# A change to a kernel

A Trainium2 kernel in Tile. Each change is traced through the code before it is run; then its result is given, and at the end why.

## The inputs

From the reference program:

~~~python
kernel_name = 'mk_perceiver_d1_seqx_r2_65d88d'
~~~

The reference program's inputs, by name, type and shape:

~~~text
x: float32 [1, 512, 512]
ctx_1024: float32 [1, 8192, 512]
L0_xattn_Wq: float32 [512, 1024]
L0_xattn_bq: float32 [1024]
L0_xattn_Wk: float32 [512, 1024]
L0_xattn_bk: float32 [1024]
L0_xattn_Wv: float32 [512, 1024]
L0_xattn_bv: float32 [1024]
L0_xattn_Wo: float32 [1024, 512]
L0_xattn_bo: float32 [512]
L0_attn_norm1_w: float32 [512]
L0_attn_norm2_w: float32 [512]
L0_attn_in_proj_w: float32 [2048, 512]
L0_attn_conv_w: float32 [1024, 1, 4]
L0_attn_conv_b: float32 [1024]
L0_attn_x_proj_w: float32 [64, 1024]
L0_attn_dt_proj_w: float32 [1024, 32]
L0_attn_dt_proj_b: float32 [1024]
L0_attn_A_log: float32 [1024, 16]
L0_attn_D: float32 [1024]
L0_attn_out_proj_w: float32 [512, 1024]
L0_attn_w1: float32 [2048, 512]
L0_attn_w3: float32 [2048, 512]
L0_attn_w2: float32 [512, 2048]
L0_ffn_router_w: float32 [16, 512]
L0_ffn_gate_up_w: float32 [16, 512, 1024]
L0_ffn_down_w: float32 [16, 512, 512]
L0_ffn_shared_gate_w: float32 [1024, 512]
L0_ffn_shared_up_w: float32 [1024, 512]
L0_ffn_shared_down_w: float32 [512, 1024]
~~~

## The kernel

This version passes the check below. Parts that the changes do not touch are left out, as marked.

~~~python
from contextlib import ExitStack
import concourse.bass as bass
import concourse.tile as tile
from concourse import mybir
from concourse.masks import make_identity
from concourse._compat import with_exitstack
F16 = mybir.dt.float16
F32 = mybir.dt.float32
AF = mybir.ActivationFunctionType
ALU = mybir.AluOpType
AX = mybir.AxisListType
PSUM = bass.MemoryType.PSUM
DRAM = bass.MemoryType.DRAM
P = 128
NQ = 512
DM = 512
NC4 = DM // P
NPAIR = 8
CH = 512
NCH = 8192 // CH
NT = CH // P
WS = 16.0
WF = 64.0
# ... lines 24 to 29 stand in the diff
    const = ctx.enter_context(tc.tile_pool(name="const", bufs=1))
    scr = ctx.enter_context(tc.tile_pool(name="scr", bufs=1, space=DRAM))
    ident = const.tile([P, P], F32, name="ident")
    make_identity(nc, ident)
    x_sb = const.tile([P, 4, DM], F32, name="x_sb")
    oT = const.tile([P, 2, NPAIR, NQ], F16, name="oT", tag="big16")
# ... lines 36 to 44 stand in the diff
    }
    y_d = scr.tile([(16 + NOV) * P, DM], F32, name="y_d")
    xd_d = scr.tile([(16 + NOV) * P, 2 * DM], F16, name="xd_d")
    def norm_stats(pool, src, tag):
        st = pool.tile([P, 4, 6], F32, name=f"st_{tag}", tag="st")
        mv = pool.tile([P, 4, 2], F32, name=f"mv_{tag}", tag="mv")
        for i in range(4):
            nc.vector.bn_stats(st[:, i, :], src[:, i, :])
            nc.vector.bn_aggr(mv[:, i, :], st[:, i, :])
        return mv
    def layernorm(pool, dst, src, tag, eps=1e-5):
        mv = norm_stats(pool, src, tag)
        rs = pool.tile([P, 4], F32, name=f"rs_{tag}", tag="rs")
        nc.vector.tensor_scalar(rs, mv[:, :, 1], eps, None, ALU.add)
        nc.scalar.activation(rs, rs, AF.Sqrt)
        nc.vector.reciprocal(rs, rs)
        for i in range(4):
            nc.vector.tensor_scalar(
                dst[:, i, :], src[:, i, :], mv[:, i, 0:1], rs[:, i : i + 1], ALU.subtract, ALU.mult
            )
    def rmsnorm(pool, dst, src, tag, eps=1e-6):
        mv = norm_stats(pool, src, tag)
        ms = pool.tile([P, 4], F32, name=f"ms_{tag}", tag="ms")
        nc.vector.tensor_mul(ms, mv[:, :, 0], mv[:, :, 0])
        nc.vector.tensor_add(ms, ms, mv[:, :, 1])
        nc.vector.tensor_scalar(ms, ms, eps, None, ALU.add)
        nc.scalar.activation(ms, ms, AF.Sqrt)
        nc.vector.reciprocal(ms, ms)
        for i in range(4):
            nc.vector.tensor_scalar(dst[:, i, :], src[:, i, :], ms[:, i : i + 1], None, ALU.mult)
    def transpose_split(psp, tag, src, hi, lo, scale=None, full=None):
        for d in range(NC4):
            pt = psp.tile([P, NQ], F32, name=f"pt_{tag}", tag=tag)
            for i in range(4):
                nc.tensor.transpose(pt[:, i * P : (i + 1) * P], src[:, i, d * P : (d + 1) * P], ident)
            if scale is None:
                nc.scalar.copy(hi[:, d, :], pt)
                nc.vector.tensor_tensor(lo[:, d, :], pt, hi[:, d, :], ALU.subtract)
                if full is not None:
                    nc.scalar.copy(full[:, d, :], pt)
            else:
                sc = scale[:, d : d + 1]
                nc.scalar.activation(hi[:, d, :], pt, AF.Copy, scale=sc)
                nc.vector.scalar_tensor_tensor(lo[:, d, :], pt, sc, hi[:, d, :], ALU.mult, ALU.subtract)
    def split_dve(hi, lo, src):
        nc.vector.tensor_copy(hi, src)
        nc.vector.tensor_tensor(lo, src, hi, ALU.subtract)
    nc.scalar.preload_act_table_set("natural_log_exp_and_others")
    late, attn = ExitStack(), ExitStack()
# ... lines 94 to 122 stand in the diff
    bq_sb = sb1.tile([P, NPAIR], F32, name="bq_sb")
    bk_sb = sb1.tile([P, NPAIR], F32, name="bk_sb")
    bv_sb = L.tile([P, NPAIR], F32, name="bv_sb")
    nc.sync.dma_start(bq_sb, a["bq"])
# ... lines 127 to 144 stand in the diff
        nc.sync.dma_start(bo_bc, a["bo"].to_broadcast((P, DM)))
        for i in range(4):
            nc.gpsimd.tensor_tensor(x_sb[:, i, :], x_sb[:, i, :], bo_bc, ALU.add)
    def mm3(ps, wh, wl, xh, xl, n, start=True, stop=True):
        for i in range(n):
# ... lines 150 to 171 stand in the diff
            u = sb3.tile([P, 2, 2, CH], F16, name="ctxc", tag="phl" if c % 2 else "ctxc", bufs=4)
            t.append(u)
            f = sb2.tile([P, 2, CH], F32, name="cf", tag="p32", bufs=4)
            nc.sync.dma_start(f, a["ctx"][c][:, j : j + 2])
            if j:
                nc.vector.tensor_copy(u[:, 0], f)
            else:
                nc.scalar.copy(u[:, 0], f)
            nc.vector.tensor_tensor(u[:, 1], f, u[:, 0], ALU.subtract)
            nc.sync.dma_start(ctx_d[c][:, j // 2], u)
        return t
    def ctx_load(c):
        t = []
        for j in range(2):
            u = sb3.tile([P, 2, 2, CH], F16, name="ctxc", tag="ctxc", bufs=4)
            nc.sync.dma_start(u, ctx_d[c][:, j])
            t.append(u)
        return t
    def kproj_units(p, c, ct, w, ks):
        wh, wl = w
        ps = ps_j.tile([P, CH], F32, name="psk", tag="pj")
        for i in range(NC4):
            nc.tensor.matmul(ps, lhsT=wh[:, i, :], rhs=ct[i // 2][:, 0, i % 2, :], start=i == 0, stop=False)
# ... lines 195 to 216 stand in the diff
            sl = slice((2 * j + t) * P, (2 * j + t + 1) * P)
            for i in range(NC4):
                nc.tensor.matmul(ps[:, t, :], lhsT=ct[i // 2][:, 0, i % 2, sl], rhs=wh[:, i, :], start=i == 0, stop=False)
# ... lines 220 to 257 stand in the diff
            nc.sync.dma_start(
# ... lines 259 to 376 stand in the diff
                    u = next(side[0], None)
# ... lines 378 to 459 stand in the diff
        for k in range(16 + NOV):
            nc.sync.dma_start(xd_d[k * P : (k + 1) * P, :], zero)
            if k >= 16 + MOV:
                nc.sync.dma_start(y_d[k * P : (k + 1) * P, :], zero.bitcast(F32))
            if k % 4 == 3 or k == 15 + NOV:
                yield
        for name in mlp_d:
            for i, dst in enumerate(mlp_d[name]):
                f = sb2.tile([P, 1024], F32, name="mpf", tag="wst", bufs=1)
                nc.sync.dma_start(f, a[name][:, i])
                yield
                for h in range(2):
                    sl = slice(h * 512, h * 512 + 512)
                    hl = sb2.tile([P, 2, 512], F16, name="mph", tag="t2k", bufs=2)
                    nc.vector.tensor_scalar(hl[:, 0], f[:, sl], WF, None, ALU.mult)
                    nc.vector.scalar_tensor_tensor(hl[:, 1], f[:, sl], WF, hl[:, 0], ALU.mult, ALU.subtract)
                    nc.sync.dma_start(dst[:, :, sl], hl)
# ... lines 477 to 550 stand in the diff
    for _ in tl:
        pass
def tail(tc, a, out, const, scr, ident, x_sb, mlp_d, oT, y_d, xd_d, psums):
    nc = tc.nc
    IW = 1.0 / WF
    H = 256
    I32 = mybir.dt.int32
    U32 = mybir.dt.uint32
    ps_s, ps_o, ps_j = psums
    oTh, oTl = oT[:, 0], oT[:, 1]
    es, M = ExitStack(), ExitStack()
    def pool(st, name, side):
        return st.enter_context(tc.tile_pool(name=name, bufs=1, side=side, reuse_waits="tile"))
    T, F = pool(es, "T", "left"), pool(es, "F", "left")
    m1, m2 = pool(M, "m1", "left"), pool(M, "m2", "left")
    def acc(i):
        if i < 3:
            return ps_s.tile([P, DM], F32, name=f"acc{i}", tag="pss")
        return ps_o.tile([P, DM], F32, name="acc3", tag="po")
    def lnexp():
        tc.keep_in_program_order(nc.scalar.preload_act_table_set("natural_log_exp_and_others"))
    def rsqrt(out_, t, n, tag):
        nc.scalar.activation(out_, t, AF.Ln)
        nc.scalar.activation(out_, out_, AF.Exp, scale=-0.5)
        w = T.tile([P, n], F32, name=f"nw_{tag}", tag=f"nwt{n}", bufs=2)
        nc.vector.tensor_mul(w, out_, out_)
        nc.vector.tensor_mul(w, w, t)
        nc.vector.tensor_scalar(w, w, -0.5, 1.5, ALU.mult, ALU.add)
        nc.vector.tensor_mul(out_, out_, w)
    def stats(src, n, tag):
        st = T.tile([P, n, 6], F32, name=f"st_{tag}", tag=f"st{n}", bufs=2)
        mv = T.tile([P, n, 2], F32, name=f"mv_{tag}", tag=f"mv{n}", bufs=2)
        for i in range(n):
            nc.vector.bn_stats(st[:, i, :], src[:, i, :])
            nc.vector.bn_aggr(mv[:, i, :], st[:, i, :])
        return mv
    def small(n, name):
        return T.tile([P, n], F32, name=name, tag=f"sm{n}", bufs=6)
    def transposeT(src, hi, lo, scale=None):
        for dd in (0, 2):
            pt = ps_j.tile([P, 2, H], F32, name="pt", tag="pj")
            for d in range(2):
                for i in range(2):
                    nc.tensor.transpose(
                        pt[:, d, i * P : (i + 1) * P], src[:, i, (dd + d) * P : (dd + d + 1) * P], ident
                    )
            if scale is None:
                nc.scalar.copy(hi[:, dd : dd + 2, :], pt)
                nc.vector.tensor_tensor(lo[:, dd : dd + 2, :], pt, hi[:, dd : dd + 2, :], ALU.subtract)
            else:
                for d in range(2):
                    sc = scale[:, dd + d : dd + d + 1]
                    nc.scalar.activation(hi[:, dd + d, :], pt[:, d], AF.Copy, scale=sc)
                    nc.vector.scalar_tensor_tensor(
                        lo[:, dd + d, :], pt[:, d], sc, hi[:, dd + d, :], ALU.mult, ALU.subtract
                    )
    def mm_block(ps, w, j, xh, xl, first=True):
        wr = w.rearrange("p x (b d m) -> p x b d m", b=2, d=NC4)
        for i in range(NC4):
            nc.tensor.matmul(ps, lhsT=wr[:, 0, j, i, :], rhs=xh[:, i, :], start=i == 0, stop=False)
            nc.tensor.matmul(ps, lhsT=wr[:, 0, j, i, :], rhs=xl[:, i, :], start=False, stop=False)
            nc.tensor.matmul(ps, lhsT=wr[:, 1, j, i, :], rhs=xh[:, i, :], start=False, stop=i == NC4 - 1)
    def mm_down(ps, xh, xl, w, j, start, stop):
        wh, wl = w[:, 0, j * 512 : j * 512 + 512], w[:, 1, j * 512 : j * 512 + 512]
        nc.tensor.matmul(ps, lhsT=xh, rhs=wh, start=start, stop=False)
        nc.tensor.matmul(ps, lhsT=xh, rhs=wl, start=False, stop=False)
        nc.tensor.matmul(ps, lhsT=xl, rhs=wh, start=False, stop=stop)
    nw = T.tile([P, 2, NC4], F32, name="nw")
    nc.sync.dma_start(nw[:, 0], a["nw1"])
    nc.sync.dma_start(nw[:, 1], a["nw2"])
# ... lines 621 to 626 left out
    nc.scalar.activation(Av, Av, AF.Exp)
    nc.vector.tensor_scalar(Av, Av, -1.0, None, ALU.mult)
# ... lines 629 to 633 left out
    nc.scalar.activation(xpw[:, 0], xpf, AF.Copy, scale=WF)
    nc.vector.scalar_tensor_tensor(xpw[:, 1], xpf, WF, xpw[:, 0], ALU.mult, ALU.subtract)
# ... lines 636 to 640 left out
    for h in range(2):
        sl = slice(h * 512, h * 512 + 512)
        dtf = m2.tile([32, 512], F32, name="dtf", tag="w2k", bufs=5)
        nc.sync.dma_start(dtf, a["dtw"][:, sl])
        nc.scalar.activation(dtw[0:32, sl], dtf, AF.Copy, scale=WF)
        nc.vector.scalar_tensor_tensor(dtw[64:96, sl], dtf, WF, dtw[0:32, sl], ALU.mult, ALU.subtract)
        dbf = m2.tile([1, 512], F32, name="dbf", tag="w2k", bufs=5)
        nc.sync.dma_start(dbf, a["dtb"][:, sl])
        dbh = m2.tile([1, 2, 512], F16, name="dbh", tag="w2k", bufs=5)
        nc.scalar.activation(dbh[:, 0], dbf, AF.Copy, scale=WF)
        nc.vector.scalar_tensor_tensor(dbh[:, 1], dbf, WF, dbh[:, 0], ALU.mult, ALU.subtract)
        nc.sync.dma_start(dtw[96:97, sl], dbh[:, 0])
        nc.sync.dma_start(dtw[97:98, sl], dbh[:, 1])
    nc.scalar.copy(dtw[32:64], dtw[0:32])
    u_sb = T.tile([P, 4, DM], F32, name="u_sb")
# ... lines 656 to 660 left out
    bc_d = [scr.tile([32, H], F32, name=f"bc_d{s}") for s in range(2)]
    def wload(n, i):
        w = F.tile([P, 2, 1024], F16, name="wpm", tag="wpm", bufs=5)
        nc.sync.dma_start(w, mlp_d[n][i])
# ... lines 665 to 667 left out
    def prep(s):
        ts_ = slice(2 * s, 2 * s + 2)
        cols = slice(s * H, s * H + H)
        mv = stats(x_sb[:, ts_, :], 2, f"l1{s}")
        v1, r1, v2, r2 = (small(2, f"{n}{s}") for n in ("v1", "r1", "v2", "r2"))
        nc.vector.tensor_scalar(v1, mv[:, :, 1], 1e-5, None, ALU.add)
# ... lines 674 to 676 left out
        nc.vector.tensor_scalar(v2, v2, 1e-6, None, ALU.add)
        rsqrt(r2, v2, 2, f"b{s}")
        nc.vector.tensor_mul(r2, r2, r1)
        h = F.tile([P, 2, DM], F32, name="h", tag="h", bufs=1)
        for i in range(2):
            nc.vector.tensor_scalar(
                h[:, i], x_sb[:, 2 * s + i], mv[:, i, 0:1], r2[:, i : i + 1], ALU.subtract, ALU.mult
            )
        for i in range(2):
            nc.vector.tensor_scalar(
                u_sb[:, 2 * s + i], x_sb[:, 2 * s + i], mv[:, i, 0:1], r1[:, i : i + 1], ALU.subtract, ALU.mult
            )
        hp = m2.tile([P, 2, NC4, H], F16, name="hT", bufs=2)
        hT[s] = hp
        transposeT(h, hp[:, 0], hp[:, 1], scale=nw[:, 0])
        yield
        xs = m2.tile([P, 2, 8, H], F16, name="xs")
        xcs = []
        def silu_split(s, i, src):
            for j in range(2):
                e = 2 * i + j
                nc.scalar.activation(xin[s][:, e], src[:, j], AF.Silu, bias=cb[:, e : e + 1])
                nc.scalar.activation(xs[:, 0, e, :], src[:, j], AF.Silu, bias=cb[:, e : e + 1])
            es_ = slice(2 * i, 2 * i + 2)
            nc.vector.tensor_tensor(xs[:, 1, es_, :], xin[s][:, es_], xs[:, 0, es_, :], ALU.subtract)
        for i in range(4):
            wi = wload("inp", i)
            ps = ps_j.tile([P, 2, H], F32, name="pxz", tag="pj")
            for j in range(2):
                mm_block(ps[:, j, :], wi, j, hp[:, 0], hp[:, 1])
# ... lines 707 to 748 left out
        nc.scalar.activation(xd, psd, AF.Copy, scale=IW)
# ... lines 750 to 758 left out
        for nq in range(4):
# ... lines 760 to 764 left out
    def delta(s, q):
# ... lines 766 to 771 left out
        rl = w2("rl")
        nc.scalar.activation(ex, pd, AF.Abs, scale=IW)
        nc.scalar.activation(rl, pd, AF.Relu, scale=IW)
        nc.scalar.activation(ex, ex, AF.Exp, scale=-1.0)
# ... lines 776 to 788 left out
        nc.scalar.activation(zs, pz, AF.Silu, scale=IW)
# ... lines 790 to 792 left out
    def scan(s, b):
        q, j = b // 2, b % 2
        if j == 0:
            dlu[s, q].append(ps_s.tile([P, 2, H], F32, name="py", tag="pss"))
        dl, du, zs, py = dlu[s, q]
        for nq in range(4):
# ... lines 799 to 818 left out
        dl, du, zs, py = dlu.pop((s, q))
# ... lines 820 to 823 left out
    def outproj(s, yT, h2, fill=None):
        wout = [wload("outp", i) for i in range(4)]
        for i in range(2):
            px = ps_j.tile([P, DM], F32, name="px", tag="pj")
            for k in range(8):
                sl = slice(i * P, (i + 1) * P)
# ... lines 830 to 833 left out
        ms, rr = small(2, f"ms{s}"), small(2, f"rr{s}")
# ... lines 835 to 845 left out
    def ffn(s, h2, names, pm):
        nf = len(mlp_d[names[0]])
        for f2 in range(nf):
            wg, wu, wd = (wload(n, f2) for n in names)
            pg = ps_j.tile([P, 2, H], F32, name="pg", tag="pj")
            pu = ps_j.tile([P, 2, H], F32, name="pu", tag="pj")
# ... lines 852 to 855 left out
            g = F2.tile([P, 2, H], F32, name="g32", bufs=2)
            nc.scalar.activation(g, pg, AF.Silu, scale=IW)
            nc.vector.scalar_tensor_tensor(g, pu, IW, g, ALU.mult, ALU.mult)
            gg = F2.tile([P, 2, 2, H], F16, name="gg", bufs=2)
# ... lines 860 to 862 left out
            for i in range(2):
                sl = slice(i * P, (i + 1) * P)
# ... lines 865 to 876 left out
    def ln2(s, xT, fill=lambda: None):
# ... lines 878 to 890 left out
        pl = ps_j.tile([P, 2, 16], F32, name="plg", tag="pj")
        for i in range(2):
            sl = slice(i * P, (i + 1) * P)
# ... lines 894 to 903 left out
        return F2.tile([P, 2, NC4, H], F16, name="h2", bufs=2)
    def wo_proj(s):
        w = [wload("Wo", i) for i in range(4)]
        for i in range(2 * s, 2 * s + 2):
            px = ps_j.tile([P, DM], F32, name="pwo", tag="pj")
            sl = slice(i * P, (i + 1) * P)
# ... lines 910 to 913 left out
    for _ in wo_proj(0):
        yield False
    for _ in prep(0):
# ... lines 917 to 919 left out
    F2, m3 = pool(es, "F2", "right"), pool(M, "m3", "right")
# ... lines 921 to 929 left out
    for _ in wo_proj(1):
# ... lines 931 to 936 left out
    for i, (s, q) in enumerate(seq):
# ... lines 938 to 942 left out
        if (s, q) == (1, 0):
            outproj(0, yTs[-1], h2s[0])
            ml = ffn(0, h2s[0], MLP, [acc(3), acc(3)])
            yTs.append(m3.tile([P, 2, 8, H], F16, name="yT", bufs=2))
# ... lines 947 to 961 left out
    for _ in ml:
# ... lines 963 to 974 left out
                    w = F.tile([P, 2, 1024], F16, name="wpm", tag="wpm", bufs=5)
# ... lines 976 to 1000 left out
    for _ in mlp1:
# ... lines 1002 to 1008 left out
    mx = G.tile([P, 4, 8], F32, name="mx8")
# ... lines 1010 to 1061 left out
    ct = G.tile([P, NOV, 16], F32, name="ct")
# ... lines 1063 to 1080 left out
    def moe_in(k):
        xd = g2.tile([P, 2, NC4, P], F16, name="xd", bufs=3)
        nc.sync.dma_start(xd, xd_d[k * P : (k + 1) * P, :].rearrange("t (x d m) -> t x d m", x=2, d=NC4))
        pt = ps_j.tile([P, 2, NC4, P], F16, name="pxd", tag="pj")
# ... lines 1085 to 1090 left out
    def moe_up(xk, ws, mid):
        pg = ps_j.tile([P, 512], F32, name="pmg", tag="pj")
        pu = ps_j.tile([P, 512], F32, name="pmu", tag="pj")
# ... lines 1094 to 1103 left out
        nc.scalar.activation(g, pg, AF.Silu, scale=IW)
        nc.vector.scalar_tensor_tensor(g, pu, IW, g, ALU.mult, ALU.mult)
        gg = F2.tile([P, 2, 512], F16, name="mgg", tag="gg", bufs=2)
# ... lines 1107 to 1109 left out
    def moe_turn(gg):
        pt = ps_j.tile([P, 2, NC4, P], F16, name="pmt", tag="pj")
# ... lines 1112 to 1118 left out
        py = acc(k % 4)
# ... lines 1120 to 1127 left out
        nc.scalar.activation(yo, py, AF.Copy, scale=IW)
# ... lines 1129 to 1143 left out
    for _ in rs0:
        pass
    for _ in ffn(1, xT1, RS, [acc(3), acc(3)]):
# ... lines 1147 to 1223 left out
~~~

## The check

Each version is built for the chip and then run in the instruction-level simulator with its race detector on. The run must end, and the outputs must be finite and agree with the reference within bounds. A version can fail by a data race, a semaphore race, a deadlock, NaN or inf, wrong values, a read of memory that it has not written, or a refusal by the build. The simulator fills memory that was never written with NaN and refuses most reads of bytes that still belong to an earlier tile. Tile gives a tile its slot at its first write; tiles of one tag take their slots in the order in which the code first writes them, while other ready work may be reordered; a deadlock over slots is found when the kernel is built.

## Change 1, to the kernel above

~~~diff
--- before.py
+++ after.py
@@ -24,6 +24,11 @@
 PSHIFT = 6.93
 NOV, MOV = 7, 2
 VW = 130
+NPASS = NPAIR // 2
+NDC = NCH // 2
+HQ = NQ // 2
+NSTEP = 32
+PASSN = 16 * (4 * 2592 + 8 * 406) + 2 * 2592 + 600
 @with_exitstack
 def perceiver_layer(ctx: ExitStack, tc: tile.TileContext, a: dict, out: bass.AP):
     nc = tc.nc
@@ -36,9 +41,10 @@
     oTh, oTl = oT[:, 0], oT[:, 1]
     ctx_d = [scr.tile([P, 2, 2, 2, CH], F16, name=f"ctx_d{c}") for c in range(NCH)]
     v_d = [
-        [scr.tile([P, NT, 4, VW], F16, name=f"v_d{g}_{c}") for c in range(NCH)]
-        for g in range(4)
+        [scr.tile([P, 2 * NT, 4, VW], F16, name=f"v_d{g}_{c}") for c in range(NDC)]
+        for g in range(NPASS)
     ]
+    k_d = [[scr.tile([P, 2, 2 * CH], F16, name=f"k_d{p}_{c}") for c in range(NDC)] for p in range(NPAIR)]
     mlp_d = {
         n: [scr.tile([P, 2, 1024], F16, name=f"{n}_d{i}") for i in range(k)]
         for n, k in (("inp", 8), ("outp", 4), ("w1", 8), ("w3", 8), ("w2", 8), ("rsg", 4), ("rsu", 4), ("rsd", 4), ("Wo", 4))
@@ -94,29 +100,27 @@
     def R(es, name, bufs):
         return es.enter_context(tc.tile_pool(name=name, bufs=bufs, side="right", reuse_waits="tile"))
     ps_s = ctx.enter_context(tc.tile_pool(name="ps_s", bufs=3, space=PSUM))
-    ps_o = ctx.enter_context(tc.tile_pool(name="ps_o", bufs=2, space=PSUM))
-    ps_j = ctx.enter_context(tc.tile_pool(name="ps_j", bufs=3, space=PSUM))
+    ps_o = ctx.enter_context(tc.tile_pool(name="ps_o", bufs=1, space=PSUM))
+    ps_j = ctx.enter_context(tc.tile_pool(name="ps_j", bufs=4, space=PSUM))
     L = R(late, "late", 1)
     sb1 = R(attn, "a1", 1)
     sb2 = R(attn, "a2", 2)
     sb3 = R(attn, "a3", 3)
-    NK = NCH + 4
-    last = [((NPAIR - 1) * NCH + c) % NK for c in range(NCH)]
-    ktiles = [(L if i in last else sb1).tile([P, 2, CH], F16, name=f"k{i}") for i in range(NK)]
     NB = 3
     btiles = []
     for i in range(NB):
-        b = L.tile([P, 2, CH], F16, name=f"kb{i}")
+        b = L.tile([P, 2, 2 * CH], F16, name=f"kb{i}")
         nc.gpsimd.memset(b[64:128], 0.0)
         nc.gpsimd.memset(b[64:65], WS * 8.0)
         btiles.append(b)
+    NQT = 4
     qlms = []
-    qhhs = [(L if i == (NPAIR - 1) % 3 else sb1).tile([P, 2, NQ], F16, name=f"qhh{i}") for i in range(3)]
-    for i in range(3):
-        t = (L if i == (NPAIR - 1) % 3 else sb1).tile([P, 2, NQ], F16, name=f"qlm{i}")
+    qhhs = [(L if i == (NPAIR - 1) % NQT else sb1).tile([P, 2, NQ], F16, name=f"qhh{i}") for i in range(NQT)]
+    for i in range(NQT):
+        t = (L if i == (NPAIR - 1) % NQT else sb1).tile([P, 2, NQ], F16, name=f"qlm{i}")
         nc.gpsimd.memset(t[64:128], 0.0)
         qlms.append(t)
-    vss = [sb1.tile([P, 2, 4, VW], F16, name=f"vs{i}") for i in range(2)]
+    vss = [sb1.tile([P, 2, 4, VW], F16, name=f"vs{i}") for i in range(3)]
     for t in vss:
         nc.gpsimd.memset(t[:, :, :, 128:129], WS)
         nc.gpsimd.memset(t[:, :, :, 129:130], 0.0)
@@ -127,18 +131,18 @@
     nc.sync.dma_start(bk_sb, a["bk"])
     nc.sync.dma_start(bv_sb, a["bv"])
     nc.vector.tensor_scalar(bk_sb, bk_sb, WS, None, ALU.mult)
-    def load_w(src, n, tag, stage=("wst", 1)):
+    def load_w(src, n, tag, stage=("wst", 1), bufs=2):
         st = sb2.tile([P, NC4, n], F32, name=f"wst_{tag}", tag=stage[0], bufs=stage[1])
         nc.sync.dma_start(st, src)
-        hi = sb2.tile([P, NC4, n], F16, name=f"wh_{tag}", tag=f"wh{tag}")
-        lo = sb2.tile([P, NC4, n], F16, name=f"wl_{tag}", tag=f"wl{tag}")
+        hi = sb2.tile([P, NC4, n], F16, name=f"wh_{tag}", tag=f"wh{tag}", bufs=bufs)
+        lo = sb2.tile([P, NC4, n], F16, name=f"wl_{tag}", tag=f"wl{tag}", bufs=bufs)
         nc.scalar.activation(hi, st, AF.Copy, scale=WS)
         nc.vector.scalar_tensor_tensor(lo, st, WS, hi, ALU.mult, ALU.subtract)
         return hi, lo
     xTh = sb1.tile([P, NC4, NQ], F16, name="xTh")
     xTl = sb1.tile([P, NC4, NQ], F16, name="xTl")
     def first_norm():
-        xn = sb2.tile([P, 4, DM], F32, name="xn", tag="runm", bufs=1)
+        xn = sb2.tile([P, 4, DM], F32, name="xn", tag="runm0", bufs=1)
         layernorm(sb1, xn, x_sb, "ln0")
         transpose_split(ps_j, "pj", xn, xTh, xTl)
         bo_bc = sb2.tile([P, DM], F32, name="bo_bc", tag="t2k", bufs=2)
@@ -150,22 +154,25 @@
             nc.tensor.matmul(ps, lhsT=wh(i), rhs=xh(i), start=start and i == 0, stop=False)
             nc.tensor.matmul(ps, lhsT=wh(i), rhs=xl(i), start=False, stop=False)
             nc.tensor.matmul(ps, lhsT=wl(i), rhs=xh(i), start=False, stop=stop and i == n - 1)
-    def qproj(p, w=None):
-        wh, wl = w or load_w(a["Wq"][p], P, "q")
+    state = [dict() for _ in range(NPAIR)]
+    def qproj(p, w):
+        wh, wl = w
         ps = ps_j.tile([P, NQ], F32, name=f"psq{p}", tag="pj")
         mm3(ps, lambda i: wh[:, i, :], lambda i: wl[:, i, :], lambda i: xTh[:, i, :], lambda i: xTl[:, i, :], NC4)
         q32 = sb2.tile([P, NQ], F32, name="q32", tag="t2k", bufs=2)
         nc.scalar.activation(q32, ps, AF.Identity, bias=bq_sb[:, p : p + 1], scale=1.0 / WS)
-        hl = sb2.tile([P, 2, NQ], F16, name="qhl", tag="t2k", bufs=2)
-        split_dve(hl[:, 0, :], hl[:, 1, :], q32)
-        qhh = qhhs[p % 3]
-        qlm = qlms[p % 3]
+        qh = sb2.tile([P, NQ], F16, name="qh", bufs=4)
+        ql = sb2.tile([P, NQ], F16, name="ql", tag="t2k", bufs=2)
+        split_dve(qh, ql, q32)
+        qhh = qhhs[p % NQT]
+        qlm = qlms[p % NQT]
         for hh in range(2):
             s = slice(hh * 64, hh * 64 + 64)
-            nc.sync.dma_start(qhh[0:64, hh, :], hl[s, 0, :])
-            nc.sync.dma_start(qhh[64:128, hh, :], hl[s, 0, :])
-            nc.sync.dma_start(qlm[0:64, hh, :], hl[s, 1, :])
-        return qhh, qlm
+            nc.sync.dma_start(qhh[0:64, hh, :], qh[s])
+            nc.sync.dma_start(qhh[64:128, hh, :], qh[s])
+            nc.sync.dma_start(qlm[0:64, hh, :], ql[s])
+        state[p]["q"] = qhh, qlm
+        return qh
     def ctx_first(c):
         t = []
         for j in (0, 2):
@@ -195,22 +202,19 @@
             nc.tensor.matmul(ps, lhsT=wh[:, i, :], rhs=ct[i // 2][:, 1, i % 2, :], start=False, stop=False)
             nc.tensor.matmul(ps, lhsT=wl[:, i, :], rhs=ct[i // 2][:, 0, i % 2, :], start=False, stop=i == NC4 - 1)
             if i < NC4 - 1:
-                yield 3
-        hl = sb3.tile([P, 2, CH], F16, name="khl", bufs=2)
+                yield 648
+        hl = sb3.tile([P, 2, CH], F16, name="khl", bufs=5)
         bk = bk_sb[:, p : p + 1]
         nc.scalar.activation(hl[:, 0, :], ps, AF.Identity, bias=bk)
         nc.vector.scalar_tensor_tensor(hl[:, 1, :], ps, bk, hl[:, 0, :], ALU.add, ALU.subtract)
-        k = ktiles[(p * NCH + c) % NK]
-        for hh in range(2):
-            s = slice(hh * 64, hh * 64 + 64)
-            nc.sync.dma_start(k[0:64, hh, :], hl[s, 0, :])
-            nc.sync.dma_start(k[64:128, hh, :], hl[s, 1, :])
-        ks[c] = k
-        yield 3
+        cs = (c % 2) * CH
+        nc.sync.dma_start(k_d[p][c // 2][:, :, cs : cs + CH], hl)
+        ks[c] = hl
+        yield 648
     vcount = [0]
     def vproj_units(g, c, ct, w, j):
         wh, wl = w
-        vs = vss[vcount[0] % 2]
+        vs = vss[vcount[0] % 3]
         vcount[0] += 1
         ps = ps_j.tile([P, 2, 256], F32, name="psv", tag="pj")
         for t in range(2):
@@ -220,38 +224,46 @@
                 nc.tensor.matmul(ps[:, t, :], lhsT=ct[i // 2][:, 0, i % 2, sl], rhs=wl[:, i, :], start=False, stop=False)
                 nc.tensor.matmul(ps[:, t, :], lhsT=ct[i // 2][:, 1, i % 2, sl], rhs=wh[:, i, :], start=False, stop=i == NC4 - 1)
                 if i == 1 or (i == 3 and t == 0):
-                    yield 3
+                    yield 648
         pv = ps.rearrange("p t (h d) -> p t h d", d=64)
         nc.scalar.copy(vs[:, :, :, 64:128], pv)
         nc.vector.tensor_tensor(vs[:, :, :, 0:64], pv, vs[:, :, :, 64:128], ALU.subtract)
-        nc.sync.dma_start(v_d[g][c][:, 2 * j : 2 * j + 2], vs)
-        yield 3
-    def smax_units(p, c, qhh, ks, runm):
-        k = ks[c]
-        for hh in range(2):
-            sf = sb3.tile([P, 4, CH], F16, name="sf", bufs=2)
-            for qt in range(4):
-                ps = ps_j.tile([P, CH], F32, name="psx", tag="pj")
-                nc.tensor.matmul(ps, lhsT=qhh[:, hh, qt * P : (qt + 1) * P], rhs=k[:, hh, :], start=True, stop=True)
-                nc.scalar.activation(sf[:, qt, :], ps, AF.Copy, scale=1.0 / (8.0 * WS))
-                if qt < 3:
-                    yield 1
-            r = runm[:, hh * 4 : hh * 4 + 4, :]
+        tt = (c % 2) * NT + 2 * j
+        nc.sync.dma_start(v_d[g][c // 2][:, tt : tt + 2], vs)
+        yield 648
+    def smax_units(c, qh, kh, runm, wide):
+        for q2 in range(2):
+            sf = sb3.tile([P, 2, 2, CH], F16, name="sf", bufs=2)
+            pss = []
+            for qi in range(2):
+                qt = 2 * q2 + qi
+                for hh in range(2):
+                    s = slice(hh * 64, hh * 64 + 64)
+                    ps = (ps_s if wide and qi else ps_j).tile([P, CH], F32, name="psx", tag="pss" if wide and qi else "pj")
+                    nc.tensor.matmul(ps, lhsT=qh[s, qt * P : (qt + 1) * P], rhs=kh[s, 0, :], start=True, stop=True)
+                    pss.append((sf[:, qi, hh, :], ps))
+                if wide and not qi:
+                    continue
+                for dst, ps in pss:
+                    nc.scalar.activation(dst, ps, AF.Copy, scale=1.0 / (8.0 * WS))
+                pss = []
+                if not qi:
+                    yield 406
+            r = runm[:, 2 * q2 : 2 * q2 + 2]
             if c == 0:
                 nc.vector.tensor_copy(r, sf)
             else:
                 nc.vector.tensor_tensor(r, r, sf, ALU.max)
-            yield 1
-    def maxrow_units(p, runm, qlm):
-        m = sb2.tile([P, 8], F32, name="mx")
-        for hh in range(2):
-            r = runm[:, hh * 4 : hh * 4 + 4, :]
-            for w in (256, 128):
-                nc.vector.tensor_tensor(r[:, :, 0:w], r[:, :, 0:w], r[:, :, w : 2 * w], ALU.max)
-            nc.vector.tensor_reduce(m[:, hh * 4 : hh * 4 + 4], r[:, :, 0:128], axis=AX.X, op=ALU.max)
+            yield 626 if wide else 406
+    def maxrow_units(p, runm):
+        qlm = state[p]["q"][1]
+        m = sb2.tile([P, 2, 4], F32, name="mx")
+        for w in (256, 128):
+            nc.vector.tensor_tensor(runm[:, :, :, 0:w], runm[:, :, :, 0:w], runm[:, :, :, w : 2 * w], ALU.max)
+        nc.vector.tensor_reduce(m.rearrange("p h q -> p q h"), runm[:, :, :, 0:128], axis=AX.X, op=ALU.max)
         yield 0
         pt = ps_j.tile([P, P], F32, name="ptm", tag="pj")
-        nc.tensor.transpose(pt[0:8, :], m, ident)
+        nc.tensor.transpose(pt[0:8, :], m.rearrange("p h q -> p (h q)"), ident)
         r = sb2.tile([8, P], F16, name="mrow")
         nc.scalar.activation(r, pt[0:8, :], AF.Copy, bias=PSHIFT, scale=-1.0)
         for hh in range(2):
@@ -259,118 +271,82 @@
                 qlm[64:65, hh, :].rearrange("o (a b) -> o a b", b=P), r[hh * 4 : hh * 4 + 4, :]
             )
         state[p]["ready"] = True
-        yield 0
+        yield 300
     bcount = [0]
-    def main_load(p, c, ks):
-        g, pp = p // 2, p % 2
+    def main_load(p, c):
         b = btiles[bcount[0] % NB]
         bcount[0] += 1
-        nc.sync.dma_start(b[0:64], ks[c][0:64])
-        v = L.tile([P, NT, 2, VW], F16, name="v", bufs=3)
-        nc.sync.dma_start(v, v_d[g][c][:, :, 2 * pp : 2 * pp + 2])
-        return b, v
-    def scores(n, st):
-        c, t = (n % NSTEP) // NT, n % NT
-        b, v = st["bv"][c]
-        k, qhh, qlm = st["ks"][c], st["q"][0], st["q"][1]
-        sl = slice(t * P, (t + 1) * P)
+        kd = k_d[p][c].rearrange("(h d) x n -> d x h n", h=2)
+        k = L.tile([P, 2, 2 * CH], F16, name="k", bufs=3)
+        nc.sync.dma_start(k[0:64], kd[:, 0])
+        nc.sync.dma_start(k[64:128], kd[:, 1])
+        nc.sync.dma_start(b[0:64], kd[:, 0])
+        v = L.tile([P, 2 * NT, 2, VW], F16, name="v", bufs=3)
+        nc.sync.dma_start(v, v_d[p // 2][c][:, :, 2 * (p % 2) : 2 * (p % 2) + 2])
+        return k, b, v
+    def scores(u, m, ld, sp):
+        p, h = u
+        k, b, v = ld
+        qhh, qlm = state[p]["q"]
+        qs = slice(h * HQ, (h + 1) * HQ)
         pss = []
-        for hh in range(2):
-            ps = ps_s.tile([P, NQ], F32, name="pss", tag="pss")
+        for i in range(2):
+            t = (m % 4) * 2 + i
+            sl = slice(t * P, (t + 1) * P)
+            ps = ps_s.tile([P, 2, HQ], F32, name="pss", tag="pss")
             pss.append(ps)
-            nc.tensor.matmul(ps, lhsT=k[:, hh, sl], rhs=qhh[:, hh, :], start=True, stop=False)
-            nc.tensor.matmul(ps, lhsT=b[:, hh, sl], rhs=qlm[:, hh, :], start=False, stop=True)
-        p32 = sb2.tile([P, 2, NQ], F32, name="p32", tag="p32", bufs=4)
-        phl = sb3.tile([P, 2, 2, NQ], F16, name="phl", tag="phl", bufs=4)
+            for hh in range(2):
+                nc.tensor.matmul(ps[:, hh], lhsT=k[:, hh, sl], rhs=qhh[:, hh, qs], start=True, stop=False)
+                nc.tensor.matmul(ps[:, hh], lhsT=b[:, hh, sl], rhs=qlm[:, hh, qs], start=False, stop=True)
+        p32 = sp[0].tile([P, 2, 2, HQ], F32, name="p32", tag="p32", bufs=sp[2])
+        phl = sp[1].tile([P, 2, 2, 2, HQ], F16, name="phl", tag="phl", bufs=4)
         ph, pl = phl[:, 0], phl[:, 1]
         sc = 1.0 / (8.0 * WS)
-        cast = n % 2 == 1
-        for hh in range(2):
-            nc.scalar.activation(p32[:, hh], pss[hh], AF.Exp, scale=sc)
+        cast = m % 2 == 1
+        for i in range(2):
+            nc.scalar.activation(p32[:, i], pss[i], AF.Exp, scale=sc)
             if not cast:
-                nc.scalar.activation(ph[:, hh], pss[hh], AF.Exp, scale=sc)
+                nc.scalar.activation(ph[:, i], pss[i], AF.Exp, scale=sc)
         if cast:
             nc.vector.tensor_copy(ph, p32)
         nc.vector.tensor_tensor(pl, p32, ph, ALU.subtract)
-        return v, t, ph, pl
-    def av_block(po, v, t, ph, pl, nq, first, last):
+        return v, ph, pl
+    def av(po, m, x):
+        v, ph, pl = x
+        kw = dict(skip_group_check=True)
+        for i in range(2):
+            t = (m % 4) * 2 + i
+            last = m == NSTEP - 1 and i == 1
+            for hh in range(2):
+                vl, vh1 = v[:, t, hh, 0:64], v[:, t, hh, 64:129]
+                for qt in range(2):
+                    o, qs = po[:, hh, qt, :], slice(qt * P, (qt + 1) * P)
+                    first = m == 0 and i == 0 and hh == 0 and qt == 0
+                    nc.tensor.matmul(o, lhsT=ph[:, i, hh, qs], rhs=vh1, start=first, stop=False, **kw)
+                    nc.tensor.matmul(o[:, 0:64], lhsT=ph[:, i, hh, qs], rhs=vl, start=False, stop=False, **kw)
+                    nc.tensor.matmul(o, lhsT=pl[:, i, hh, qs], rhs=vh1, start=False, stop=last, **kw)
+    def unit_end(u, po, sp):
+        p, h = u
+        oq = sp.tile([P, 2, 2, 64], F32, name="oq", tag="oq", bufs=1)
+        rl = sp.tile([P, 2, 2], F32, name="rl", tag="rl", bufs=1)
+        nc.vector.reciprocal(rl, po[:, :, :, 64])
         for hh in range(2):
-            vl, vh1 = v[:, t, hh, 0:64], v[:, t, hh, 64:129]
-            for qt in range(nq):
-                o, qs = po(hh, qt), slice(qt * P, (qt + 1) * P)
-                kw = dict(skip_group_check=True)
-                nc.tensor.matmul(o, lhsT=ph[:, hh, qs], rhs=vh1, start=first(hh, qt), stop=False, **kw)
-                nc.tensor.matmul(o[:, 0:64], lhsT=ph[:, hh, qs], rhs=vl, start=False, stop=False, **kw)
-                nc.tensor.matmul(o, lhsT=pl[:, hh, qs], rhs=vh1, start=False, stop=last, **kw)
-    def av(n, st, x):
-        v, t, ph, pl = x
-        m = n % NSTEP
-        av_block(
-            lambda hh, qt: st["po"][hh][:, qt, :], v, t, ph, pl, 4,
-            lambda hh, qt: m == 0 and qt == 0, m == NSTEP - 1,
-        )
-    HQ = NQ // 2
-    def scores_half(m, h, st, hp):
-        c, t = m // NT, m % NT
-        b, v = st["bv"][c]
-        k, qhh, qlm = st["ks"][c], st["q"][0], st["q"][1]
-        sl, qs = slice(t * P, (t + 1) * P), slice(h * HQ, (h + 1) * HQ)
-        ps = ps_s.tile([P, 2, HQ], F32, name="psh", tag="pss")
-        for hh in range(2):
-            nc.tensor.matmul(ps[:, hh], lhsT=k[:, hh, sl], rhs=qhh[:, hh, qs], start=True, stop=False)
-            nc.tensor.matmul(ps[:, hh], lhsT=b[:, hh, sl], rhs=qlm[:, hh, qs], start=False, stop=True)
-        p32 = hp[0].tile([P, 2, HQ], F32, name="p32h", tag="p32", bufs=4)
-        phl = hp[1].tile([P, 2, 2, HQ], F16, name="phlh", tag="phl", bufs=4)
-        ph, pl = phl[:, 0], phl[:, 1]
-        sc = 1.0 / (8.0 * WS)
-        nc.scalar.activation(p32, ps, AF.Exp, scale=sc)
-        if m % 4 == 0:
-            nc.vector.tensor_copy(ph, p32)
-        else:
-            nc.scalar.activation(ph, ps, AF.Exp, scale=sc)
-        nc.vector.tensor_tensor(pl, p32, ph, ALU.subtract)
-        return v, t, ph, pl
-    def av_half(m, po, x):
-        v, t, ph, pl = x
-        av_block(
-            lambda hh, qt: po[:, hh, qt, :], v, t, ph, pl, 2,
-            lambda hh, qt: m == 0 and hh == 0 and qt == 0, m == NSTEP - 1,
-        )
-    def turn_out(sp, p, oq, nq, q0):
-        pt = ps_j.tile([P, nq, P], F32, name="pto", tag="pj")
-        for qt in range(nq):
+            nc.vector.tensor_tensor(
+                oq[:, :, hh, :], po[:, hh, :, 0:64], rl[:, hh].unsqueeze(2).to_broadcast((P, 2, 64)), ALU.mult
+            )
+        yield
+        pt = ps_j.tile([P, 2, P], F32, name="pto", tag="pj")
+        for qt in range(2):
             nc.tensor.transpose(pt[:, qt, :], oq[:, qt].rearrange("q h d -> q (h d)"), ident)
         bv = bv_sb[:, p : p + 1]
-        qs = slice(q0, q0 + nq * P)
+        qs = slice(h * HQ, (h + 1) * HQ)
         ptf = pt.rearrange("d q n -> d (q n)")
         nc.scalar.activation(oTh[:, p, qs], ptf, AF.Identity, bias=bv)
         nc.vector.scalar_tensor_tensor(oTl[:, p, qs], ptf, bv, oTh[:, p, qs], ALU.add, ALU.subtract)
-    def quotient(sp, heads, nq):
-        oq = sp.tile([P, nq, 2, 64], F32, name="oq", tag="t2k", bufs=2)
-        for hh, o in enumerate(heads):
-            rl = sp.tile([P, nq], F32, name="rl", tag="rl", bufs=2)
-            nc.vector.reciprocal(rl, o[:, :, 64])
-            nc.vector.tensor_tensor(
-                oq[:, :, hh, :], o[:, :, 0:64], rl.unsqueeze(2).to_broadcast((P, nq, 64)), ALU.mult
-            )
-        return oq
-    def end_half(p, h, po, sp):
-        oq = quotient(sp, [po[:, hh] for hh in range(2)], 2)
-        turn_out(sp, p, oq, 2, h * HQ)
-    def main_end(p, po):
-        oq = quotient(sb2, po, 4)
         yield
-        turn_out(sb2, p, oq, 4, 0)
-        yield
-    NSTEP = NCH * NT
-    state = [dict() for _ in range(NPAIR)]
-    LEAD = 2
-    def vsched(p, c):
-        return [p]
+    passes = [0]
     def filler():
         side = []
-        wvs = {}
-        mr = None
         def pump(k):
             for _ in range(k):
                 while side:
@@ -378,82 +354,69 @@
                     if u is None:
                         side.pop(0)
                         continue
+                    yield u
                     if u:
+                        break
+        def pass_weights(g):
+            pr = (2 * g, 2 * g + 1)
+            return (
+                [load_w(a["Wk"][p], P, "k", bufs=4) for p in pr],
+                load_w(a["Wv"][g], 256, "v"),
+                [load_w(a["Wq"][p], P, "q") for p in pr],
+            )
+        mr = []
+        for g in range(NPASS):
+            pr = (2 * g, 2 * g + 1)
+            if g == 0:
+                wk0 = load_w(a["Wk"][0], P, "k", bufs=4)
+                nct = ctx_first(0)
+                wk = [wk0, load_w(a["Wk"][1], P, "k", ("p32", 4), bufs=4)]
+                wv = load_w(a["Wv"][0], 256, "v", ("p32", 4))
+                nc.sync.dma_start(x_sb, a["x"])
+                wq = [load_w(a["Wq"][p], P, "q", ("t2k", 2)) for p in pr]
+            else:
+                wk, wv, wq = nw
+                qh = [qproj(p, w) for p, w in zip(pr, wq)]
+                yield 2 * 2592
+            runm = [sb2.tile([P, 4, 2, CH], F16, name=f"runm{i}", tag=f"runm{i}", bufs=1) for i in range(2)] if g else None
+            ks = [[None] * NCH for _ in pr]
+            for c in range(NCH):
+                if c == NCH - 2 and g < NPASS - 1:
+                    nw = pass_weights(g + 1)
+                ct = nct
+                nxt = g * NCH + c + 1
+                if nxt < NPASS * NCH:
+                    nct = ctx_first(nxt) if nxt < NCH else ctx_load(nxt % NCH)
+                gens = [kproj_units(p, c, ct, wk[i], ks[i]) for i, p in enumerate(pr)]
+                gens += [vproj_units(g, c, ct, wv, j) for j in range(2)]
+                for n, gen in enumerate(gens):
+                    for u in gen:
                         yield u
-                        break
-        def flush():
+                        yield from pump(1)
+                    if mr and c == 0:
+                        yield from mr.pop(0)
+                if g == 0 and c == 0:
+                    first_norm()
+                    qh = [qproj(p, w) for p, w in zip(pr, wq)]
+                    yield 2 * 2592
+                    runm = [sb2.tile([P, 4, 2, CH], F16, name=f"runm{i}", tag=f"runm{i}", bufs=1) for i in range(2)]
+                side += [smax_units(c, qh[i], ks[i][c], runm[i], g == 0) for i in range(2)]
             while side:
-                for u in side.pop(0):
-                    yield u
-        for p in range(NPAIR):
-            st = state[p]
-            if p == 0:
-                wk = load_w(a["Wk"][0], P, "k")
-                nct = ctx_first(0)
-                wvs[0] = load_w(a["Wv"][0], 256, "v", ("acc0", 2))
-                nc.sync.dma_start(x_sb, a["x"])
-                wq = load_w(a["Wq"][0], P, "q", ("t2k", 2))
-            else:
-                wk, wq = nw
-                st["q"] = qproj(p, wq)
-                runm = sb2.tile([P, 8, CH], F16, name="runm", tag="runm", bufs=1)
-            st["ks"] = [None] * NCH
-            for c in range(NCH):
-                if c == (NCH - 1 if p else NCH - 4) and p < NPAIR - 1:
-                    nw = load_w(a["Wk"][p + 1], P, "k"), load_w(a["Wq"][p + 1], P, "q")
-                    if p % 2:
-                        wvs[p // 2 + 1] = load_w(a["Wv"][p // 2 + 1], 256, "v")
-                ct = nct
-                nxt = p * NCH + c + 1
-                if nxt < NPAIR * NCH:
-                    nct = ctx_first(nxt) if nxt < NCH else ctx_load(nxt % NCH)
-                gens = [kproj_units(p, c, ct, wk, st["ks"])]
-                for x in vsched(p, c):
-                    gens.append(vproj_units(x // 2, c, ct, wvs[x // 2], x % 2))
-                cost = 12 * len(gens) + 8
-                for gen in gens:
-                    for u in gen:
-                        yield u / cost
-                        for v in pump(1 if len(gens) > 1 else 2):
-                            yield v / cost
-                    if mr is not None and c == 1:
-                        for u in mr:
-                            yield 0
-                        mr = None
-                for x in vsched(p, c):
-                    vdone.add((x // 2, c, x % 2))
-                for v in flush():
-                    yield v / cost
-                if p == 0 and c == 0:
-                    first_norm()
-                    st["q"] = qproj(0, wq)
-                    runm = sb2.tile([P, 8, CH], F16, name="runm", tag="runm", bufs=1)
-                if p and c == 0:
-                    mr = maxrow_units(p - 1, prevm, state[p - 1]["q"][1])
-                    yield next(mr)
-                side.append(smax_units(p, c, st["q"][0], st["ks"], runm))
-                yield None
-            prevm = runm
-        for u in flush():
-            yield u / 8
-        yield None
-        mr = maxrow_units(p, runm, st["q"][1])
-        yield next(mr)
-        yield 0.75
-        for u in mr:
-            yield 0
-        yield None
-    vdone = set()
-    PE = {mybir.EngineType.PE}
+                yield from pump(1)
+            mr = [maxrow_units(p, runm[i]) for i, p in enumerate(pr)]
+            for x in mr:
+                yield next(x)
+            if g == NPASS - 1:
+                for x in mr:
+                    yield from x
+            passes[0] = g + 1
     fill = filler()
     done = [0.0]
-    def advance(cells):
-        while done[0] < cells:
-            u = next(fill, 1e9)
-            if u is None:
-                done[0] = float(int(done[0] + 1e-6) + 1 if done[0] - int(done[0]) > 1e-6 else int(done[0]))
-            else:
-                done[0] = min(done[0] + u, float(int(done[0]) + 1 - 1e-4)) if u < 1e8 else 1e9
+    def advance(ns):
+        while done[0] < ns:
+            u = next(fill, None)
+            done[0] = 1e12 if u is None else done[0] + u
+    PE = {mybir.EngineType.PE}
     def weight_prep():
         zero = sb2.tile([P, 2 * DM], F16, name="zero", tag="t2k", bufs=2)
         nc.gpsimd.memset(zero, 0.0)
@@ -477,74 +440,79 @@
                     yield
     ms = ExitStack()
     ms.enter_context(tc.manual_schedule(engines=PE))
-    if True:
-        advance(NCH + LEAD)
-        pend = []
-        early = weight_prep()
-        for n in range((NPAIR - 1) * NSTEP):
-            p, m = n // NSTEP, n % NSTEP
-            st = state[p]
-            if m == 0:
-                assert st.get("ready")
-                st["po"] = [ps_o.tile([P, 4, 65], F32, name=f"po{hh}", tag="po") for hh in range(2)]
-                st["bv"] = {}
-            if m % NT == 0:
-                c = m // NT
-                for cc in (0, 1) if c == 0 else (c + 1,):
-                    if cc < NCH:
-                        assert {(p // 2, cc, 0), (p // 2, cc, 1)} <= vdone
-                        st["bv"][cc] = main_load(p, cc, st["ks"])
-            cur = scores(n, st)
-            tgt = lambda f: (p + 1) * NCH + LEAD + (m + f) / NT
-            advance(tgt(0.5))
-            if len(pend) > 1:
-                av(*pend.pop(0))
-            if p and m == 1:
-                ender = main_end(p - 1, state[p - 1]["po"])
-                next(ender)
-            if p and m == 4:
-                next(ender)
-            advance(tgt(1.0))
-            pend.append((n, st, cur))
-            if 4 <= m < 52 and m % 2 == 0:
-                next(early, None)
-        st = state[NPAIR - 1]
-        assert st.get("ready") and next(early, 1) == 1
-        hp = (sb2, sb3)
-        for h in range(2):
-            po = ps_o.tile([P, 2, 2, 65], F32, name=f"poh{h}", tag="po")
-            q = []
-            st["bv"] = {}
-            for m in range(NSTEP):
-                if m % NT == 0:
-                    c = m // NT
-                    for cc in (0, 1) if c == 0 else (c + 1,):
-                        if cc < NCH:
-                            st["bv"][cc] = main_load(NPAIR - 1, cc, st["ks"])
-                cur = scores_half(m, h, st, hp)
-                if pend:
-                    av(*pend.pop(0))
-                while not pend and len(q) >= 2:
-                    av_half(q[0][0], po, q.pop(0)[1])
-                q.append((m, cur))
-                if h == 0 and m == 1:
-                    ender = main_end(NPAIR - 2, state[NPAIR - 2]["po"])
-                    next(ender)
-                if h == 0 and m == 4:
-                    next(ender)
-                if h == 1:
-                    if m == 0:
-                        tl = tail(tc, a, out, const, scr, ident, x_sb, mlp_d, oT, y_d, xd_d, (ps_s, ps_o, ps_j))
-                        ready = False
-                    if m >= 2 and not ready:
-                        ready = next(tl)
-            for x in q:
-                av_half(x[0], po, x[1])
-            end_half(NPAIR - 1, h, po, hp[0])
-            if h == 0:
-                attn.close()
-                ms.close()
-                hp = (R(late, "late2", 1),) * 2
+    units = [(p, h) for p in range(NPAIR) for h in range(2)]
+    NLAST = len(units) - 1
+    LEAD = 11500
+    loads = {}
+    def load(j):
+        if j < len(units) * NDC:
+            loads[j] = main_load(units[j // NDC][0], j % NDC)
+    while passes[0] < 1:
+        advance(done[0] + 1)
+    start = done[0]
+    load(0)
+    advance(start + LEAD)
+    load(1)
+    pend, enders, early = [], [], weight_prep()
+    NFILL = 12 * NSTEP - 4
+    rate = (NPASS - 1) * PASSN / NFILL
+    sp = (sb2, sb3, 4)
+    po = []
+    def drain():
+        pu, pm, px = pend.pop(0)
+        if pm == 0:
+            po[:] = [ps_o.tile([P, 2, 2, 65], F32, name="po", tag="po")]
+        av(po[0], pm, px)
+        if pm == NSTEP - 1:
+            e = unit_end(pu, po[0], sp[0])
+            next(e)
+            enders.append(e)
+    for n in range(NLAST * NSTEP):
+        u, m = units[n // NSTEP], n % NSTEP
+        if m == 0:
+            assert state[u[0]].get("ready"), u
+        if m % 4 == 0 and n:
+            load(n // 4 + 1)
+        cur = scores(u, m, loads[n // 4], sp)
+        advance(start + LEAD + (n + 0.5) * rate)
+        if enders and m == 4:
+            for _ in enders.pop(0):
+                pass
+        while len(pend) > (2 if m == 2 else 1):
+            drain()
+        advance(start + LEAD + (n + 1.0) * rate)
+        pend.append((u, m, cur))
+        if n < NFILL and n % 2 == 0:
+            next(early, None)
+    while pend:
+        drain()
+    assert next(early, 1) == 1 and next(fill, None) is None
+    while enders:
+        for _ in enders.pop(0):
+            pass
+    attn.close()
+    ms.close()
+    late2 = R(late, "late2", 1)
+    sp = (late2, late2, 3)
+    u = units[NLAST]
+    ready, tl = False, None
+    for m in range(NSTEP):
+        n = NLAST * NSTEP + m
+        if m % 4 == 0:
+            load(n // 4 + 1)
+        cur = scores(u, m, loads[n // 4], sp)
+        while len(pend) > 1:
+            drain()
+        pend.append((u, m, cur))
+        if m == 0:
+            tl = tail(tc, a, out, const, scr, ident, x_sb, mlp_d, oT, y_d, xd_d, (ps_s, ps_o, ps_j))
+        for _ in range(2):
+            if m >= 1 and not ready:
+                ready = next(tl)
+    while pend:
+        drain()
+    for _ in enders.pop(0):
+        pass
     while not ready:
         ready = next(tl)
     late.close()
~~~

### Trace

**1. Hunks in order.**
- Constants: NPASS=4, NDC=8, HQ=256, NSTEP=32, PASSN.
- `v_d` becomes [P,8,4,130] × 4 × 8. New DRAM `k_d` is [P,2,1024] × 8 × 8.
- `ps_o` goes 2→1 and `ps_j` 3→4. `ktiles` are removed, `btiles` double, NQT=4, and there are three `vss`.
- `load_w` takes `bufs`. `xn` moves to tag `runm0`.
- `qproj` splits into `qh` (bufs 4) and `ql` (`t2k`).
- `kproj_units` gets `khl` bufs 5 and stores to `k_d`.
- `vproj_units` gets a new index `tt`. `smax_units` uses K=64 matmuls. `maxrow_units` works on 4-D `runm`.
- `main_load`, `scores`, `av` and `unit_end` are rewritten per half unit.
- `filler` handles two pairs per pass.
- The main loop runs 15 units, and a last loop runs the 16th and pumps `tail` up to twice per step.

**2. PSUM banks.** 3+1+4 = 8 banks. `po` is 2·2·65·4 = 1040 bytes and `pss` is 2·256·4 = 2048 bytes, so each fits one bank.

**3. Row tiles in `smax_units`.** `lhsT=qh[s,…]` and `rhs=kh[s,0,:]` both start at partition 0 or 64. The Trainium skill, "PSUM — Partial Sum Buffer", states that different row tiles may not write one bank at once. Each `(qi, hh)` calls `.tile(...)` for its own `ps`, so hh=0 and hh=1 land in separate banks. Wide mode holds two `pj` and two `pss` tiles until its copies, with no `yield` in between.

**4. `pj` slots.** `pump(1)` runs with one `psk` or `psv` open, and it adds two `psx`. A suspended filler holds at most one open tile, because `pss = []` precedes each `yield 406`. `unit_end` adds `pto`. The peak is 3 of 4 slots.

**5. Accumulation bits.** In `scores`, the `ps[:,0]` group (start, stop) ends before `ps[:,1]` starts. The second start clears bits but leaves data. In `av`, `first` holds only for m=0, i=0, hh=0, qt=0, and the four regions use disjoint columns. The same skill page allows this: later groups find their bits clear and overwrite on their first write.

**6. Indices.** `k_d[p][c//2]` takes columns `(c%2)*512`. c=0 gives tile 0, 0:512, and c=15 gives tile 7, 512:1024. For `v_d`, `tt` is 0, 2 for even c and 4, 6 for odd c, which covers 0..7. In `scores`, `loads[n//4]` is double chunk m//4 and `t=(m%4)*2+i` runs 0..7, so 32 steps × 2 tiles = 64 key tiles = 8192 keys. `kd[:,0]` puts the hi part of both heads at partitions 0:64 and `kd[:,1]` puts lo at 64:128, which matches `qhh` holding hi twice. `m` is laid out (h q), so the rows `r[hh*4:hh*4+4]` belong to head hh. The maximum now uses hi·hi only. It is a shift rounded to F16 that enters the numerator and column 64 alike, so it cancels.

**7. Slots of `khl`, `qh`, `runm`.** A narrow smax yields 4 times, so a chunk needs 8 pumps. A chunk gives 16 pumps (4 generators × 4 yields), so chunk c's smax ends during the two kproj generators of chunk c+1. At most 4 `khl` tiles of 5 are live. `qh` uses 2 per pass of 4 slots. The new `runm` tiles are first written in chunk 1, after `mr.pop(0)` has finished at c=0. The old `runm` is last read before the first `yield 0`. `xn` is finished before `runm0` is first written.

**8. Weight slots.** `pass_weights` runs at c=14. Tag `whk` has 4 slots for 2 live plus 2 new. `whv` has 2 slots for 1 live plus 1 new. `whq` has 2 slots, and its previous holders finished in `qproj`. The staging tag `wst` (1 slot) has no yield inside `load_w`. `weight_prep`, however, loads `f` into `wst` and then yields before reading it. A `load_w` traced in that gap writes a new `wst` tile while the vector reads of `f` come later in the code. Only PE is under `manual_schedule`. The readers of `f` need only `t2k` slots, and those are released by ops that do not depend on the new `wst` tile. `zero` gives up its `t2k` slot after the zero stores, and `bo_bc` is read at once. No cycle shows here.

**9. Does the filler's pacing match PASSN?** Each generator yields 4 × 648 = 2592, so a chunk gives 4·2592 + 8·406 = 13616. Sixteen chunks give 217856. Adding 5184 for `qproj` and 600 for two maxrows gives 223640, which equals PASSN. The rate is 3·223640/380 = 1765.6 per step.
- `advance(start + LEAD)` covers pass 1's `qproj` (5184), kproj (2592), maxrow 0 (300), kproj (2592) and maxrow 1 (300), for 10968 ≤ 11500. Pairs 0 and 1 are ready at n=0.
- Pair 2 is needed at n=128, where the target is 11500 + 225995 = 237495. The need is 223640 + 10968 = 234608, so the assert holds.
- `load(32)` comes at n=124 and reads chunks 0 and 1 of pass 1, which were written long before. The last double chunk is read at n≈152.
- Pair 6 is needed at n=384. The filler total after `start` is 3·223640 + 600 = 671520. The target 11500 + 1765.6n passes that at n≈374, so the filler is exhausted in time.

**10. Is a `qhh`/`qlm` tile overwritten while still in use?** `qhhs[p % NQT]` with NQT=4 means pair 4 shares tile 0 with pair 0, and pair 5 shares tile 1 with pair 1. Pass 2's `qh = [qproj(p, w) …]` is traced once `done` reaches start + 223640 − the already counted part.
- Pass 1 yields 5184 + 600 + 217856 = 223640, and `qproj(4)` and `qproj(5)` follow immediately.
- That point is reached when 11500 + 1765.6·x > 223640, so x > 120.2.
- Pair 1 occupies units 2 and 3, which are n = 64..127.
- So at n=120 the code writes pair 5's queries into `qhhs[1]` and `qlms[1][0:64]`.
- For n=121..127, `scores` still runs u=(1,1) with `qhh, qlm = state[p]["q"]`, which are those same persistent tiles.
- Tile orders the accesses as traced, so there is no race. These seven steps read pair 5's queries against pair 1's keys, which covers 14 of 64 key tiles for queries 256:512.

**11. The later pass.** `qproj(6)` and `qproj(7)` come at 447280, so x > 246.8. They write tiles 2 and 3, while pair 3 runs until n=255. Steps 247..255 of unit (3,1) read pair 7's queries.

**12. Finite or inf?** Row 64 of `qlm` still holds pair 1's −max + 6.93, because it is rewritten only in maxrow(5). That comes at 447280 + about 10968, long after. The exponent becomes s′ − max + 6.93 and is written to F16 `ph`, which overflows above 65504 = e^11.09. Overflow therefore needs a foreign score s′ more than 4.16 above the row maximum over 8192 keys. The input scales are not printed.
- With scores of unit spread or smaller, s′ stays below that.
- With widely spread scores, the rows differ in query norm. Across 256 queries × 2 heads × 1792 keys, an excess of 4.16 is likely.
- An excess gives `ph` = inf and `pl = p32 − ph` = −inf, and NaN follows in `av`.
- The three-term hi/lo splits, the running maximum and PSHIFT all suggest peaked softmax with large scores.

**13. Remaining places.** `weight_prep` gets 190 pumps; the `tail` yields are left out. The SBUF total cannot be formed. Removing 20 `ktiles` frees 40 KiB, against growth in `k`, `b`, `v`, `khl` and `runm1` of roughly the same size. `btiles` (3) rotate with only the current and next load live.

**14. Weighing.** The overwrite in steps 10–11 is certain on every schedule if the build succeeds. A refusal for space is possible but not shown. The result is either finite and wrong or NaN, depending on the score scale. The finite mismatch follows from the printed lines alone, while overflow needs an unseen input scale. The forecast is wrong values, with NaN a close second.

Verdict before the run: it gives wrong values (chance of passing: 6 in 100).

### Result

The version deadlocked.

~~~text
DeadlockException: Deadlock detected!
Tile acc3_34356 (needed by I-34577, InstMatmult from kernel.py::583) is waiting for a slot of tag 'po' of pool 'ps_o' (bufs=1); all of that tag's slots are held by acc3_34355.
Tile gg_34813 (needed by I-34814, InstTensorCopy from kernel.py::828) is waiting for a slot of tag 'gg' (without tag= or offset=, a tile's tag is its name) of pool 'F2' (bufs=2); all of that tag's slots are held by gg_34514, gg_34642.
Tile g32_35109 (needed by I-35110, InstActivation from kernel.py::825) is waiting for a slot of tag 'g32' (without tag= or offset=, a tile's tag is its name) of pool 'F2' (bufs=2); all of that tag's slots are held by g32_34810, g32_34938.
Tile wpm_35181 (needed by I-35182, InstDMACopy from kernel.py::632) is waiting for a slot of tag 'wpm' (without tag= or offset=, a tile's tag is its name) of pool 'F' (bufs=5); all of that tag's slots are held by wpm_34459, wpm_34587, wpm_34758, wpm_34886, wpm_35057.
If the tiles on a line above must be live at the same time, raise bufs= for their tag or give some of them another tag.
  line 1187, in kernel: with _tile.TileContext(nc) as tc:
~~~

## Trying a fix

The first message line holds the fault: `acc3_34356` waits for tag `po` of `ps_o`, whose one slot `acc3_34355` holds. `ffn(..., [acc(3), acc(3)])` is printed twice and passes two accumulators, presumably both live until the last `f2`. The change cut `ps_o` from 2 to 1; the `gg`, `g32` and `wpm` lines likely queue behind that matmul. A second `po` slot is needed. Returning the bank from `ps_j` keeps 3+2+3=8 and serves left-out callers; attention peaks at 3 `pj`. Step 10's overwrite is hidden behind this. Pass 1's 5184 lies inside `start`, so it begins after `scores` 117. Moving `qproj` behind chunk 0's projections and maxrows, with a smaller `LEAD`, puts it after the old pair without more SBUF.

~~~diff
--- before.py
+++ after.py
@@ -101,6 +101,6 @@
         return es.enter_context(tc.tile_pool(name=name, bufs=bufs, side="right", reuse_waits="tile"))
     ps_s = ctx.enter_context(tc.tile_pool(name="ps_s", bufs=3, space=PSUM))
-    ps_o = ctx.enter_context(tc.tile_pool(name="ps_o", bufs=1, space=PSUM))
-    ps_j = ctx.enter_context(tc.tile_pool(name="ps_j", bufs=4, space=PSUM))
+    ps_o = ctx.enter_context(tc.tile_pool(name="ps_o", bufs=2, space=PSUM))
+    ps_j = ctx.enter_context(tc.tile_pool(name="ps_j", bufs=3, space=PSUM))
     L = R(late, "late", 1)
     sb1 = R(attn, "a1", 1)
@@ -377,7 +377,4 @@
             else:
                 wk, wv, wq = nw
-                qh = [qproj(p, w) for p, w in zip(pr, wq)]
-                yield 2 * 2592
-            runm = [sb2.tile([P, 4, 2, CH], F16, name=f"runm{i}", tag=f"runm{i}", bufs=1) for i in range(2)] if g else None
             ks = [[None] * NCH for _ in pr]
             for c in range(NCH):
@@ -396,6 +393,7 @@
                     if mr and c == 0:
                         yield from mr.pop(0)
-                if g == 0 and c == 0:
-                    first_norm()
+                if c == 0:
+                    if g == 0:
+                        first_norm()
                     qh = [qproj(p, w) for p, w in zip(pr, wq)]
                     yield 2 * 2592
@@ -443,5 +441,5 @@
     units = [(p, h) for p in range(NPAIR) for h in range(2)]
     NLAST = len(units) - 1
-    LEAD = 11500
+    LEAD = 4000
     loads = {}
     def load(j):
~~~

Two `po` slots hold both accumulators, and the tail regains its old bank counts. With 648 inside `start`, later query projections begin after 233960 and 457600; at `LEAD` 4000 these are x=130.2 and 256.9, past steps 127 and 255. Pairs 2, 4 and 6 are still ready by 128, 256 and 384. SBUF demand is unchanged. The risks are three `pj` slots filled exactly by `psk` and two `psx`, and faults in left-out tail lines. Chance of passing: 77 in 100.

The patched version passed the check.

The passing run bears out the two-slot need, though the try presumed from left-out lines that both accumulators stay open. The patch cures the deadlock. It gives up the fourth `ps_j` bank and the single `po` bank, starts later passes' query projections after chunk 0, and shortens `LEAD`. The `qproj` and `LEAD` hunks were not tested alone, so the overwrite and its cure rest on counting; the patched version was not run on a chip.

## Why change 1 failed

The message gives the rule: tiles of one tag that are live together need a slot each. `acc(3)` always draws on tag `po`, so `[acc(3), acc(3)]` asks for two slots. Before the change `bufs=2` supplied them.

A second rule rests on counting, not on a run: a persistent tile reused by index, as in `qhhs[p % NQT]`, may be rewritten only after the last traced read of its old contents. Tile's ordering keeps such a rewrite free of a race, not of wrong values.

On a chip. The build stops while the instructions are being ordered, so no program exists and nothing reaches a chip.

The trace in hindsight. Step 1 noted "`ps_o` goes 2→1", but step 2 checked only "3+1+4 = 8 banks" and tile sizes. No step listed the users of tag `po`. Step 13 left `tail` aside because "the `tail` yields are left out". The printed `acc`, both `[acc(3), acc(3)]` calls and the loop nest of `ffn` pointed to two live tiles against one slot. A build-time deadlock ranks before any wrong value, so step 14 misranked.

Steps 9 to 12 miscount by 5184. `passes[0] = g + 1` follows yields of 0, so pass 1's `yield 2 * 2592` is counted before `start`. Readiness of pairs 0 and 1 needs 5784, not 10968; pairs 2 and 3 together need 229424; the filler total is 666336. The overwrites fall at 218456 (x > 117.2, steps 118 to 127) and 442096 (x > 243.9, steps 244 to 255). In step 12, maxrow(5) comes at 442096 + about 10968, and ten steps cover 20 key tiles (2560 keys), not 14 (1792 keys). The finding itself stands by count. No run showed it: the failing version stopped at the build, and the patched version already moves the projections to x = 130.2 and 256.9.

To carry over. When a change lowers `bufs` of a pool, list every `.tile()` call on that pool's tags, including those in unchanged functions that receive the pool as an argument, and count how many tiles are live at once. Two accumulator tiles of one tag that are filled in the same loop and live together need two slots.
